# A change to a kernel

A Trainium2 kernel in Tile. Each change is traced through the code before it is run; then its result is given, and at the end why.

## The inputs

From the reference program:

~~~python
kernel_name = 'mk_adj_preln_d2_adj_1024_c7a37e'
def setup_inputs(seed: int = 0):
    np.random.seed(seed)
    _w = jnp.asarray
    def _rec_inputs():
        import jax
        import jax.numpy as jnp
        _gk = jax.random.key(seed)
        x = 7.22e-05 + 1 * jax.random.normal(jax.random.fold_in(_gk, 1), (2708, 1024), jnp.float32)
        _w = (1.0 + jnp.arange(2708, dtype=jnp.float32)) ** -0.5
        _w = _w / _w.mean()
        _pij = jnp.clip(0.0118168 * _w[:, None] * _w[None, :], 0.0, 1.0)
        _a = jax.random.uniform(jax.random.fold_in(_gk, 2), (2708, 2708)) < _pij
        adj = _a.astype(jnp.int32)
        return x, adj
    x, adj = _rec_inputs()
    def _L0_gnn_setup():
        import jax, jax.numpy as jnp
        import numpy as np
        N, D, O = (8192, 1024, 1024)
        key = jax.random.key(seed)
        ks = jax.random.split(key, 6)
        s = 1.0 / np.sqrt(D)
        x = jax.random.normal(ks[0], (N, D), dtype=jnp.float32)
        adj = jax.random.randint(ks[1], (N, N), 0, 2, dtype=jnp.int32)
        Wf = jax.random.normal(ks[2], (D, D), dtype=jnp.float32) * s
        Wg = jax.random.normal(ks[3], (D, D), dtype=jnp.float32) * s
        W = jax.random.normal(ks[4], (D, O), dtype=jnp.float32) * s
        bf = jnp.zeros((D,), dtype=jnp.float32)
        bg = jnp.zeros((D,), dtype=jnp.float32)
        bW = jnp.zeros((O,), dtype=jnp.float32)
        return {'x': x, 'adj': adj, 'Wf': Wf, 'bf': bf, 'Wg': Wg, 'bg': bg, 'W': W, 'bW': bW}
    _L0_gnn_all = _L0_gnn_setup()
    _L0_gnn_in = {k: v for k, v in _L0_gnn_all.items() if k in ('Wf', 'bf', 'Wg', 'bg', 'W', 'bW', )}
    del _L0_gnn_all
    def _L1_gnn_setup():
        import jax, jax.numpy as jnp
        import numpy as np
        N = 8192
        F_IN = 1024
        F_OUT = 1024
        ALPHA = 0.2
        NEG_INF = -9000000000000000.0
        key = jax.random.key(seed)
        k0, k1, k2, k3, k4 = jax.random.split(key, 5)
        input = jax.random.normal(k0, (N, F_IN), dtype=jnp.float32)
        W = jax.random.normal(k1, (F_IN, F_OUT), dtype=jnp.float32) * np.sqrt(2.0 / (F_IN + F_OUT)).astype(np.float32)
        a1 = jax.random.normal(k2, (F_OUT, 1), dtype=jnp.float32) * 0.05
        a2 = jax.random.normal(k3, (F_OUT, 1), dtype=jnp.float32) * 0.05
        adj = jax.random.randint(k4, (N, N), 0, 2, dtype=jnp.int32)
        return {'input': input, 'adj': adj, 'W': W, 'a1': a1, 'a2': a2}
    _L1_gnn_all = _L1_gnn_setup()
    _L1_gnn_in = {k: v for k, v in _L1_gnn_all.items() if k in ('W', 'a1', 'a2', )}
    del _L1_gnn_all
    return {
        "x": x,
        "adj": adj,
        "L0_gnn_Wf": _L0_gnn_in["Wf"],
        "L0_gnn_bf": _L0_gnn_in["bf"],
        "L0_gnn_Wg": _L0_gnn_in["Wg"],
        "L0_gnn_bg": _L0_gnn_in["bg"],
        "L0_gnn_W": _L0_gnn_in["W"],
        "L0_gnn_bW": _L0_gnn_in["bW"],
        "L1_gnn_W": _L1_gnn_in["W"],
        "L1_gnn_a1": _L1_gnn_in["a1"],
        "L1_gnn_a2": _L1_gnn_in["a2"],
    }
~~~

## The kernel

This version passes the check below. Parts that the changes do not touch are left out, as marked.

~~~python
from contextlib import ExitStack
import concourse.bass as bass
import concourse.tile as tile
from concourse import mybir
from concourse.masks import make_identity
from concourse._compat import with_exitstack
FP = mybir.dt.float32
BF = mybir.dt.bfloat16
I32 = mybir.dt.int32
AF = mybir.ActivationFunctionType
OP = mybir.AluOpType
AX = mybir.AxisListType
BIG = 2.0 ** 100
EPS = 1e-5
ALPHA = 0.2
P = 128
W = 512
B32 = 32
M1, M5, M6, M7, M3, M2, M4 = range(7)
BY_SCORES = (M1, M6, M5, M2, M7, M3, M4)
class InOrder:
    class Engine:
        def __init__(self, owner, engine):
            self.owner, self.engine = owner, engine
        def __getattr__(self, name):
            f = getattr(self.engine, name)
            def issue(*a, **k):
                i = f(*a, **k)
                return self.owner.tc.keep_in_program_order(i) if self.owner.hold else i
            return issue
    def __init__(self, tc):
        self.tc, self.nc, self.hold = tc, tc.nc, False
        self.vector = self.Engine(self, tc.nc.vector)
    def __getattr__(self, name):
        return getattr(self.nc, name)
# ... lines 36 to 51 left out
):
    nc = InOrder(tc)
    N, D = x.shape
    NC = D // P
    NH = NC // 2
    NP = N // W
    NM = P // 2
    NY = N - NP * W - P
# ... lines 60 to 62 left out
    F = W // P
    MONO, TINY = F * NP, F * NP + 1
    NT = TINY + 1
# ... lines 66 to 74 left out
    NCOL = sum(len(q) for q in pieces)
    HALF = first_col[1] + F
    col_of = {t: first_col[p] + i for p in reversed(range(NP)) for i, (t, _) in enumerate(pieces[p])}
    pairs = [(t, t + 1) for t in range(0, MONO, 2)]
    NQ = len(pairs)
    pair_of = {t: (t // 2, t % 2) for t in range(MONO)}
    LEFT = NQ
    units = pairs + [(MONO, TINY)]
    order_of_units = [(q, k) for k in range(2) for q in range(NQ)] + [(LEFT, 0), (LEFT, 1)]
    WX, HX = width[0], width[0] // 2
    consts = ctx.enter_context(tc.tile_pool(name="consts", bufs=1))
    slots = ctx.enter_context(tc.tile_pool(name="slots", bufs=54))
    strm = ctx.enter_context(tc.tile_pool(name="strm", bufs=12))
    gts = ctx.enter_context(tc.tile_pool(name="gts", bufs=1))
    stats = ctx.enter_context(tc.tile_pool(name="stats", bufs=4))
    psum = ctx.enter_context(tc.tile_pool(name="psum", bufs=8, space=bass.MemoryType.PSUM))
    dram = ctx.enter_context(tc.tile_pool(name="dram", bufs=1, space=bass.MemoryType.DRAM))
    def slot(name, shape=(P, WX), dt=FP):
        return slots.tile(list(shape), dt, tag="slot", name=name)
    def stream(name, shape=(P, D), dt=FP):
        return strm.tile(list(shape), dt, tag="strm", name=name)
    def in_16(o, i):
        n = o.shape[0]
        k = n // 16 * 16
        return [(o, i)] if n in (k, 1) or not k or i.shape[0] != n else [(o[:k], i[:k]), (o[k:], i[k:])]
    def load(o, i):
        for a, b in in_16(o, i):
            tc.keep_in_program_order(nc.sync.dma_start(a, b))
    def store(o, i):
        for a, b in in_16(o, i):
            nc.gpsimd.dma_start(a, b)
    def bank(name, shape=(P, W), dt=FP):
        return psum.tile(list(shape), dt, tag="bank", name=name)
    def both(name):
        return [gts.tile([P, NH * WX], FP, tag=f"gt{e}", name=f"{name}{e}") for e in range(2)]
    hs_d = [dram.tile([P, 8, NH, P], FP, name=f"hs_d{q}") for q in range(NQ)]
    groups = [[q, q + 1] for q in range(0, NQ, 2)]
    group_of = {q: (i, j) for i, g in enumerate(groups) for j, q in enumerate(g)}
    assert sorted(group_of) == list(range(NQ))
    hg_d = [[dram.tile([P, 7, len(g), W], FP, name=f"hg{l}_d{i}") for i, g in enumerate(groups)] for l in range(2)]
    hsl_d = dram.tile([P, 2, NH, P], FP, name="hsl_d")
    hgl_d = [dram.tile([P, 2, W + P], FP, name=f"hgl{l}_d") for l in range(2)]
    md_d = dram.tile([P, 7, NH, W], FP, name="md_d")
    wt_d = [dram.tile([P, 4, NH, W], FP, name=f"wt{l}_d") for l in range(2)]
    mk_d = [dram.tile([P, NQ + 1, 2, width[p]], BF, name=f"mk_d{p}") for p in range(NP)]
    x1_d = [dram.tile([P if t < TINY else NY, D], FP, name=f"x1_d{t}") for t in range(NT)]
    ident = consts.tile([P, P], FP, name="ident")
    make_identity(nc, ident)
    eps = consts.tile([P, 1], FP, name="eps")
    nc.vector.memset(eps, EPS)
    ones = consts.tile([P, P], FP, name="ones")
    nc.vector.memset(ones, 1.0)
    tinyT = consts.tile([P, 2, NH, B32], FP, name="tinyT")
    carry = consts.tile([P, 2, NH, P], FP, name="carry")
    flip = [0]
    def copy(o, i):
        flip[0] ^= 1
        (nc.vector.tensor_copy if flip[0] else nc.scalar.copy)(o, i)
    later, credit = [], [0.0]
    def put(us, go, fetch=None, takes_psum=False, ready=None):
        later.append([us, fetch, go, takes_psum, ready])
    def one():
        for it in later[:2]:
            if it[1]:
                it[1]()
                it[1] = None
        us, _, go = later.pop(0)[:3]
        go()
        return us
    def behind(us, psum_free=False):
        credit[0] = min(credit[0] + us, 2 * us)
        while later and credit[0] > 0 and (psum_free or not later[0][3]) and (not later[0][4] or later[0][4]()):
            credit[0] -= one()
    def flush():
        while later:
            one()
    wab = [consts.tile([P, D], FP, name=f"wab{k}") for k in range(2)]
    def row_to_all(v, t):
        load(t, bass.AP(tensor=v.tensor, offset=v.offset, ap=[[0, P], [1, D]]))
        return t
    junk = consts.tile([P, W], BF, name="junk")
    def dot(o, a, b, more=0.0):
        n = o.shape[0]
        part = stats.tile([P, 2], FP, name="part")
        for e in range(2):
            nc.vector.scalar_tensor_tensor(junk[:n], a[e], 1.0, b[e], op0=OP.mult, op1=OP.mult, accum_out=part[:n, e:e + 1])
        nc.vector.scalar_tensor_tensor(o, part[:n, 0:1], more, part[:n, 1:2], op0=OP.add, op1=OP.add)
    def halves(t):
        return [t[:, e * W:(e + 1) * W] for e in range(2)]
    def row_halves(name, from_stream=False):
        return halves(stream(name)) if from_stream else [slot(name)[:, :W] for _ in range(2)]
    def spread(o, cols):
        at = 0
        for g in range(0, len(cols), 4):
            ps = bank("sp_ps")
            w = 0
            for cl in cols[g:g + 4]:
                n = cl.shape[0]
                nc.tensor.transpose(ps[:, w:w + n], cl.to_broadcast([n, P]), ident[:n, :n])
                w += n
            copy(o[:, at:at + w], ps[:, :w])
            at += w
    def add(o, a, b):
        nc.vector.tensor_tensor(o, a, b, OP.add)
    def sub(o, a, b):
        nc.vector.tensor_tensor(o, a, b, OP.subtract)
    def columns_of(p, col):
        return [col[:n, i:i + 1] for i, (_, n) in enumerate(pieces[p])]
    def load_rows_of(t, o, a):
        for e in range(2):
            if t == TINY:
                nc.gpsimd.memset(o[e], 0.0)
            for ps, r in places[t]:
                load(o[e][ps], a[r:r + ps.stop - ps.start, e * W:(e + 1) * W])
    def by_quarters(a, r, e):
        return [(slice(B32 * g, B32 * g + NY), a[r:r + NY, e * W + g * P:e * W + (g + 1) * P]) for g in range(P // B32)]
    of_rows = {}
    def moments(t):
        n = t[0].shape[0]
        st = stats.tile([P, 2, 6], FP, name="bn")
        for e in range(2):
            nc.vector.bn_stats(st[:n, e], t[e])
        mv = stats.tile([P, 2], FP, name="mv")
        nc.vector.bn_aggr(mv[:n], st[:n].rearrange("p a b -> p (a b)"))
        rs = stats.tile([P, 2], FP, name="rs")
        nc.scalar.activation(rs[:n, :1], mv[:n, 1:2], AF.Sqrt, bias=eps[:n])
        of_rows[id(t)] = mv, rs
    def normalize(t, into=None):
        n = t[0].shape[0]
        if id(t) not in of_rows:
            moments(t)
        mv, rs = of_rows.pop(id(t))
        nc.vector.reciprocal(rs[:n, :1], rs[:n, :1])
        nc.vector.tensor_scalar(rs[:n, 1:], mv[:n, :1], rs[:n, :1], -1.0, op0=OP.mult, op1=OP.mult)
        for e in range(2):
            nc.scalar.activation((into or t)[e], t[e], AF.Relu, bias=rs[:n, 1:], scale=rs[:n, :1])
    def left_h(l, hm, ht):
        for e in range(2):
            store(hgl_d[l][:, e, :W], hm[e])
            for d in range(NH):
                g = slice(B32 * d, B32 * (d + 1))
                store(hgl_d[l][g, e, W:], ht[e][g, d * P:(d + 1) * P])
    def pair_h(l, q, ha, hb):
        n = P
        on = nc.vector if l else nc.gpsimd
        g1, g2 = stream("g1", (P, 2, W)), stream("g2", (P, 2, W))
        s1, s2, s3, s4 = g1[:n, 0], g1[:n, 1], g2[:n, 0], g2[:n, 1]
        on.tensor_tensor(s1, ha[1], hb[1], OP.add)
        on.tensor_tensor(s2, s1, ha[0], OP.subtract)
        on.tensor_tensor(s3, ha[0], ha[1], OP.subtract)
        on.tensor_tensor(s4, hb[0], s2, OP.subtract)
        i, j = group_of[q]
        for m, h in ((M1, ha[0]), (M2, hb[0]), (M4, hb[1])):
            store(hg_d[l][i][:n, m, j], h)
        store(hg_d[l][i][:n, M5:M6 + 1, j], g1[:n])
        store(hg_d[l][i][:n, M7:M3 + 1, j], g2[:n])
    u = consts.tile([P, NC], FP, name="u")
    v = consts.tile([P, NC], FP, name="v")
    c0 = consts.tile([P, 1], FP, name="c0")
    r_ = consts.tile([P, NCOL], FP, name="r")
    vb = [None, None]
    made, turned_tiles = set(), set()
    def make_pairs():
        xs, hT = {}, {}
        def fetch(q):
            xs[q] = []
            for t in units[q]:
                xs[q].append(row_halves("x"))
                load_rows_of(t, xs[q][-1], x)
        def norms(q):
            for k in range(2):
                normalize(xs[q][k])
        def rows(q):
            left_h(0, *xs[q]) if q == LEFT else pair_h(0, q, *xs[q])
        def turned(q, k, e):
            t = units[q][k]
            ps = bank("h_ps", (P, NH, P))
            for c in range(NH):
                nc.tensor.transpose(ps[:, c, :], xs[q][k][e][:, c * P:(c + 1) * P], ident)
            for i, (s, n) in enumerate(pieces[0]):
                if s == t:
                    o = first_h[e].rearrange("p (c i) -> p c i", c=NH)[:, :, i * P:i * P + n]
                    nc.vector.tensor_copy(o, ps[:, :, :n])
            return ps
        def transposes(q):
            if q == LEFT:
                two = stream("hsl", (P, 2, NH, P))
                for e in range(2):
                    nc.scalar.copy(two[:, e], turned(q, 0, e))
                    nc.scalar.copy(tinyT[:, e], turned(q, 1, e)[:, :, :B32])
                store(hsl_d.rearrange("p e c j -> p (e c j)"), two.rearrange("p e c j -> p (e c j)"))
            else:
                ts = [stream("hsT", (P, 2, NH, P)) for _ in range(4)]
                hT[q] = ts, lambda i: ts[i // 2][:, i % 2]
                for k, e, i in ((0, 0, 0), (0, 1, 3), (1, 0, 7), (1, 1, 6)):
                    nc.scalar.copy(hT[q][1](i), turned(q, k, e))
            turned_tiles.update(units[q])
        def sums(q):
            if q == LEFT:
                return
            ts, i = hT.pop(q)
            at = {m: i(k) for k, m in enumerate(BY_SCORES)}
            add(at[M5], i(7), at[M4])
            sub(at[M6], at[M5], at[M1])
            sub(at[M7], at[M1], i(7))
            sub(at[M3], at[M2], at[M6])
            for g, t in enumerate(ts):
                store(hs_d[q][:, 2 * g:2 * g + 2].rearrange("p m c j -> p (m c j)"), t.rearrange("p m c j -> p (m c j)"))
        def dots(q):
            for k, t in enumerate(units[q]):
                c = col_of[t]
                dot(r_[:, c:c + 1], xs[q][k], [vb[e][:, :W] for e in range(2)], c0)
                if t == MONO:
                    nc.gpsimd.dma_start(r_[:NM, HALF:HALF + 1], r_[NM:, c:c + 1])
        def drop(q, what):
            seen.setdefault(q, set()).add(what)
            if len(seen[q]) == 2:
                xs.pop(q)
        def last(q):
            sums(q)
            drop(q, "sums")
            made.add(q)
        def bias(q):
            dots(q)
            drop(q, "dots")
        seen = {}
        put_norms = lambda q: put(4.2, lambda: norms(q), lambda: fetch(q))
        put_rows = lambda q: put(0.5, lambda: rows(q))
        put_dots = lambda q: put(3.2, lambda: bias(q), ready=lambda: vb[0] is not None)
        todo = [0, 1, LEFT] + list(range(2, NQ))
        put_norms(todo[0])
        for i, q in enumerate(todo):
            if i + 1 < len(todo):
                put_norms(todo[i + 1])
            put_rows(q)
            put(0.5, lambda q=q: transposes(q), takes_psum=True)
            if i > 1:
                put_dots(q)
            put(2.7 if q != LEFT else 0.0, lambda q=q: last(q))
            if i == 1:
                put_dots(todo[0])
                put_dots(todo[1])
    def make_until(q):
        while min(q, NQ - 1) not in made:
            one()
    def load_rows(w, c, name):
        t = stream(name)
        load(t, w[c * P:(c + 1) * P, :])
        return t
    wgT, wfT, M, m_left = [None, None], {}, {}, {}
    def fetch_wg(b):
        return [load_rows(wg, 4 * b + i, "wg") for i in range(4)]
    def transposed_wg(b, ws):
        wgT[b] = [slot(f"wgT{c}_{b}")[:, :W] for c in range(NC)]
        turn = lambda ps, c, i: nc.tensor.transpose(ps[:, i * P:(i + 1) * P], ws[i][:, c * P:(c + 1) * P], ident)
        if b == 0:
            ps = [bank("wT_ps") for _ in range(NC)]
            for i in range(4):
                for c in range(NC):
                    turn(ps[c], c, i)
            for c in range(NC):
                copy(wgT[b][c], ps[c])
            return
        for c in range(NC):
            ps = bank("wT_ps")
            for i in range(4):
                turn(ps, c, i)
            nc.scalar.copy(wgT[b][c], ps)
    def bias_of_g(i, ws):
        dot(u[:, i:i + 1], halves(ws[i % 4]), halves(bfb))
    def transposed_wf(a):
        wt = rows_of_wf.pop(a)
        wfT[a] = [slot(f"wfT{a}_{e}", (P, NH, P)) for e in range(2)]
        for e in range(2):
            ps = bank("wT_ps", (P, NH, P))
            for c in range(NH):
                nc.tensor.transpose(ps[:, c, :], wt[:, e * W + c * P:e * W + (c + 1) * P], ident)
            nc.scalar.copy(wfT[a][e], ps)
        dot(v[:, a:a + 1], halves(wt), halves(bgb))
    def side_of_q(m, k, s):
        m_left[m, k] = s
        store(md_d[:, m, k, :], s)
    def half_row_of_M(a, b):
        ps = bank("M_ps")
        for c in range(NC):
            nc.tensor.matmul(ps, wfT[a][c // NH][:, c % NH, :], wgT[b][c], start=(c == 0), stop=(c == NC - 1))
        M[a, b] = slot(f"M{a}_{b}")[:, :W]
        nc.scalar.copy(M[a, b], ps)
        if b == 0:
            side_of_q(M1 if a < NH else M2, a % NH, M[a, b])
    def left_of_q(k):
        a11, a12, a21, a22 = M.pop((k, 0)), M.pop((k + NH, 0)), M.pop((k, 1)), M.pop((k + NH, 1))
        s1, s2, s4 = (slot(f"ms{i}")[:, :W] for i in range(3))
        add(s1, a21, a22)
        side_of_q(M5, k, s1)
        sub(s2, s1, a11)
        side_of_q(M6, k, s2)
        sub(s4, a12, s2)
        side_of_q(M3, k, s4)
        sub(a21, a11, a21)
        side_of_q(M7, k, a21)
        side_of_q(M4, k, a22)
# ... lines 377 to 382 left out
    later[0][1]()
    later[0][1] = None
    bfb = row_to_all(bf, wab[0])
    transposed_wg(0, ws)
# ... lines 387 to 402 left out
    for k in range(NH):
        for a in (k, k + NH):
            half_row_of_M(a, 1)
            wfT.pop(a)
            behind(5.5, True)
        left_of_q(k)
    while not turned_tiles.issuperset(t for t, _ in pieces[0]):
        one()
    picks = []
    for name, gs in (("pick_lo", (0, 1)), ("pick_hi", (0, 2, 3))):
        t = consts.tile([P, P], FP, name=name)
# ... lines 414 to 419 left out
        picks.append(t)
    def accumulate(left, right, K, h, order, then, evict, name, prepare={}, rate=0.0, by_k=False, more={}):
        acc = {}
        at = {M1: "x", M2: "x", M5: "y", M3: "y", M6: "z", M7: "z", M4: "v" if by_k else "z"}
        for m in order:
            start = at[m] not in acc
            if start:
                acc[at[m]] = [bank(f"{name}{at[m]}{d}") for d in range(NH)]
            ps = [t[:, :h] for t in acc[at[m]]]
            for k, d in ([(k, d) for k in range(K) for d in range(NH)] if by_k else
                         [(k, d) for d in range(NH) for k in range(K)]):
                nc.tensor.matmul(ps[d], left(m, k, d), right(m, k), start=(start and k == 0),
                                 stop=(k == K - 1 and m not in more), skip_group_check=True)
                if by_k and d == NH - 1 and k % 3 == 2:
                    behind(rate)
                if by_k and d == NH - 1 and k == K // 2 and (m, k) in more:
                    more[m, k]()
                if not by_k and k == K - 1:
                    evict[m](d, ps[d])
                    behind(rate)
            if by_k:
                if m in more:
                    more[m](ps)
                for d in range(NH):
                    evict[m](d, ps[d])
                behind(rate)
            if m in prepare:
                prepare[m]()
            if m in then:
                then[m]()
    def in_pairs(name):
        return [slot(f"{name}_{g}", (P, 2, HX)) for g in range(2)]
    def project_q(p, then={}):
        w = width[p]
        h = w // 2
        R = first_h if p == 0 else both("hT")
        lo, hi = (t.rearrange("p (c i) -> p c i", c=NH) for t in R)
        o = 0
        for t, n in pieces[p]:
            if p == 0:
                break
            for e, side in enumerate((lo, hi)):
                s = side[:, :, o:o + n]
                if t == TINY:
                    nc.scalar.copy(s, tinyT[:, e, :, :NY])
                elif t == MONO:
                    load(s, hsl_d[:, e, :, NM:])
                else:
# ... lines 468 to 474 left out
        def second():
            for g in range(2):
                sub(lo[:, 2 * g:2 * g + 2, :h], hi[:, 2 * g:2 * g + 2, h:w], T1[g][:, :, :h])
        def fourth():
            sub(hi[:, :, :h], hi[:, :, :h], lo[:, :, :h])
        B = [in_pairs(f"B{m}") for m in range(7)]
        m1, m15, u2 = in_pairs("m1"), in_pairs("m15"), in_pairs("u2")
        part = lambda t, d: t[d // 2][:, d % 2, :h]
        L = {}
        def left(m, k, d):
            if m not in L:
                L.clear()
                if p == 0:
                    L[m] = [m_left.pop((m, k)) for k in range(NH)]
                else:
                    two = [stream(f"md{m}", (P, 2, W)) for _ in range(2)]
                    for g in range(2):
                        load(two[g], md_d[:, m, 2 * g:2 * g + 2, :])
                    L[m] = [two[k // 2][:, k % 2] for k in range(NH)]
            return L[m][k][:, d * P:(d + 1) * P]
        def right(m, k):
            return {M1: lo[:, k, :h], M2: hi[:, k, :h], M3: hi[:, k, h:w], M5: T1[k // 2][:, k % 2, :h],
                    M6: lo[:, k, :h], M7: lo[:, k, h:w], M4: hi[:, k, :h]}[m]
        def plus(o, a, bias, b):
            nc.vector.scalar_tensor_tensor(o, a, bias, b, op0=OP.add, op1=OP.add)
        def sides(m):
            for g in range(2):
                i = lambda t: t[g][:, :, :h]
                if m == M3:
                    sub(i(B[M5]), i(u2), i(B[M1]))
                elif m == M7:
                    sub(i(B[M6]), i(B[M3]), i(B[M5]))
                    sub(i(B[M7]), i(B[M3]), i(u2))
                else:
                    sub(i(B[M4]), i(B[M2]), i(B[M6]))
# ... lines 510 to 517 left out
        accumulate(left, right, NH, h, (M1, M2, M5, M6, M3, M7, M4), then, evict, "q",
                   {M1: second, M2: fourth, M3: lambda: sides(M3), M7: lambda: sides(M7), M4: lambda: sides(M4)},
                   rate=1.2 if p == 0 else 1.5)
        return B
    mk_sb = {}
    def mask_maker(p):
        r0, w = base[p], width[p]
        NG, NB = P // B32, W // B32
        tail = -(-(w - W) // B32)
        raw, neg = {}, {}
        def columns(q):
            if q < LEFT:
                return [[start_of_tile(t) + P * g for g in range(NG)] for t in pairs[q]]
            return [[base[g // 2] + W + g % 2 * B32 for g in range(NG)], [base[2] + W] * NG]
        def fetch(q):
            a = stream("adj_i", (P, NB, 2, B32), I32)
            b = slot("adj_t", (P, tail, 2, B32), I32) if tail else None
            raw[q] = a, b
            c0, c1 = columns(q)
            def square_rows(t, blocks, g, k, r, j, n):
                load(t[B32 * g:B32 * (g + 1), :, k] if k is not None else
                     t[B32 * g:B32 * (g + 1)].rearrange("p b k c -> p b (k c)"),
                     adj[r:r + blocks * B32, j:j + n].rearrange("(b r) j -> r b j", r=B32))
            for t, blocks, r in ((a, NB, r0), (b, tail, r0 + W)):
                for g in range(NG if t is not None else 0):
                    if q < LEFT:
                        square_rows(t, blocks, g, None, r, c0[g], 2 * B32)
                    else:
                        for k, c in enumerate((c0, c1)):
                            square_rows(t, blocks, g, k, r, c[g], B32)
        def convert(q):
            a, b = raw.pop(q)
            neg[q] = []
            for t, blocks in ((a, NB), (b, tail)):
                if t is not None:
                    m = slot("nm", (P, 2, blocks, B32), BF)
                    nc.vector.tensor_scalar(m, t.rearrange("p b k c -> p k b c"), 0.0, -BIG, op0=OP.is_le, op1=OP.mult)
                    neg[q].append(m)
        def turn(q, k):
            if k == 0:
                mk_sb[p, q] = slot("mask", (P, 2, WX), BF)
            mk = mk_sb[p, q]
            m = neg[q]
            nc.vector.transpose(mk[:, k, :W].rearrange("p (s g r) -> p g s r", s=F, g=NG),
                                m[0][:, k].rearrange("p (g s) c -> p g s c", g=NG))
            if tail:
                nc.vector.transpose(mk[:, k, W:W + tail * B32].rearrange("p (b r) -> p b r", r=B32), m[1][:, k])
            if k == 1:
                neg.pop(q)
                store(mk_d[p][:, q], mk[:, :, :w])
        return fetch, convert, turn
    makers = [mask_maker(p) for p in range(NP)]
    def first_masks(p, step):
        fetch, convert, turn = makers[p]
        if step == 0:
            fetch(0)
            fetch(1)
        elif step == 1:
            convert(0)
        else:
            turn(0, 0)
            turn(0, 1)
    def load_mask(p, q, k):
        mt = slot("maskl", (P, WX), BF)
        w = width[p]
        load(mt[:, :w], mk_d[p][:, q, k, :])
        return mt
    def column_max(p, acc, between=None):
        m = stats.tile([P, 5], FP, name="mcol")
# ... lines 587 to 599 left out
    def inverse_sums(p, acc):
        w = width[p]
        r = slot("rr")
        for o in range(0, w, w // 2):
            ps = bank("sum_ps")[:, :w // 2]
            nc.tensor.matmul(ps, ones, acc[:, o:o + w // 2], start=True, stop=True)
            nc.vector.reciprocal(r[:, o:o + w // 2], ps)
        return r
    exps, LAG = [0], 2
    def exps_until(n):
        while exps[0] < n:
            one()
    def total(p, sm, s, n, start):
        w = width[p]
        if start:
            nc.vector.tensor_copy(sm[:, :w], s[:, :w])
        else:
            add(sm[:n, :w], sm[:n, :w], s[:n, :w])
    def aggregate(l, p, S, sm, then={}, rate=3.0):
        w = width[p]
        h = w // 2
        lo, hi = slice(0, h), slice(h, w)
        T1 = [slot("T1", (P, 2, HX)) for _ in range((NQ + 1) // 2)]
        t1 = lambda q: T1[q // 2][:, q % 2, :h]
        wa_ = lambda q: S[pairs[q][0]]
        wb_ = lambda q: S[pairs[q][1]]
        exps_until(NQ)
        for q in range(NQ):
            sub(t1(q), wa_(q)[:, hi], wa_(q)[:, lo])
        def second():
            exps_until(2 * NQ + 2 + LAG)
            for q in range(NQ):
                sub(wa_(q)[:, hi], wb_(q)[:, hi], wa_(q)[:, hi])
            for q in range(NQ):
                sub(wa_(q)[:, lo], wb_(q)[:, hi], t1(q))
        def fourth():
            for q in range(NQ):
                sub(wb_(q)[:, lo], wb_(q)[:, lo], wa_(q)[:, lo])
        hc = {}
        def left(m, q, d):
            i, j = group_of[q]
            if (m, i) not in hc:
                hc[m, i] = stream("hc", (P, 2, W))
                load(hc[m, i], hg_d[l][i][:, m])
            return hc[m, i][:, j, d * P:(d + 1) * P]
        def left_over(ps, e, s, start=False):
            two = stream("hl", (P, W + P))
            load(two, hgl_d[l][:, e])
            for d in range(NH):
                nc.tensor.matmul(ps[d], two[:, d * P:(d + 1) * P], S[MONO][:, s], start=start, stop=False,
                                 skip_group_check=True)
            for d in range(NH):
                g = slice(B32 * d, B32 * d + NY)
                nc.tensor.matmul(ps[d], two[g, W:], S[TINY][g, s], start=False, stop=True, skip_group_check=True)
        def into_m15():
            ps = [bank(f"gw{d}")[:, :h] for d in range(NH)]
            left_over(ps, 1, hi, True)
            for d in range(NH):
                add(get("m15", d), ps[d], get("m15", d))
        def right(m, q):
            if m == M5:
                return t1(q)
            s = wa_(q) if m in (M1, M6, M7) else wb_(q)
            return s[:, hi if m in (M3, M7) else lo]
        G = [None, None]
        tmp = {}
        part = lambda t, d: t[d // 2][:, d % 2, :h]
        def g(e, d, s):
            if G[0] is None:
                G[:] = both("gT")
            return G[e].rearrange("p (c i) -> p c i", c=NH)[:, d, s]
        def get(name, d):
            if name not in tmp:
                tmp[name] = in_pairs(name)
            return part(tmp[name], d)
# ... lines 675 to 682 left out
        of = lambda e, s: G[e].rearrange("p (c i) -> p c i", c=NH)[:, :, s]
        by = lambda s, k: inverse[0][:, s].rearrange("p (o i) -> p o i", o=1).to_broadcast([P, NH, k])
        def scale():
            for e, s, k in ((0, slice(0, w), w), (1, hi, h)):
                nc.gpsimd.tensor_tensor(of(e, s), of(e, s), by(s, k), OP.mult)
        accumulate(left, right, NQ, h, (M1, M5, M2, M6, M3, M7, M4), then, evict, "g",
                   {M5: second, M2: fourth, M3: lambda: inverse.append(inverse_sums(p, sm)), M7: scale}, rate=rate,
                   by_k=True, more={M2: lambda ps: left_over(ps, 0, lo), M3: lambda ps: left_over(ps, 0, hi),
                                    M4: lambda ps: left_over(ps, 1, lo), (M7, NQ // 2): into_m15})
        nc.vector.tensor_tensor(of(1, lo), of(1, lo), by(lo, h), OP.mult)
        return [t.rearrange("p (c i) -> p c i", c=NH) for t in G]
    w_in = [w0, w1]
    def right_of_W(l, k, los, his):
        b11, b12, b21, b22 = los[:, :W], los[:, W:], his[:, :W], his[:, W:]
        t1 = slot("wT1")[:, :W]
        sub(t1, b12, b11)
        sub(b12, b22, b12)
        sub(b22, b22, t1)
        sub(b21, b21, b22)
        for i, s in enumerate((t1, b22, b12, b21)):
            store(wt_d[l][:, i, k, :], s)
    def load_W(l, m):
        ts = [stream("w", (P, 2, W)) for _ in range(2)]
        for g, t in enumerate(ts):
            if m in (M1, M2, M3):
                r, c = (2 * g * P, 0) if m == M1 else ((2 * g + NH) * P, 0 if m == M2 else W)
                load(t, w_in[l][r:r + 2 * P, c:c + W].rearrange("(k p) o -> p k o", p=P))
            else:
                load(t, wt_d[l][:, {M5: 0, M6: 1, M7: 2, M4: 3}[m], 2 * g:2 * g + 2, :])
        return [ts[k // 2][:, k % 2] for k in range(NH)]
    def project(l, p, G, finish, then={}, by_pair=False, rate=2.0):
        col = lambda i: [t[:, :, i * P:(i + 1) * P] for t in G]
        todo = [(full(p)[i], full(p)[i + 1], col(i), col(i + 1)) for i in range(0, F, 2)]
# ... lines 716 to 724 left out
        start_of([t for g in todo for t in g[:2]] + ([other] if other else []))
        lefts = []
        for ta, tb, (a11, a12), (a21, a22) in todo:
            s = [slot(f"ps{i}", (P, NH, P)) for i in range(4)]
# ... lines 729 to 731 left out
            sub(s[3], a12, s[1])
            lefts.append({M1: a11, M2: a12, M5: s[0], M6: s[1], M7: s[2], M3: s[3], M4: a22})
        acc1 = {}
        def for_other(m, w_):
# ... lines 736 to 739 left out
            for k in range(NH):
# ... lines 741 to 744 left out
                for g in range(P // B32):
                    nc.tensor.matmul(ps[B32 * g:B32 * (g + 1)], G[e][:, k, W:W + B32], w_[k][:, g * P:(g + 1) * P],
                                     start=(start and k == 0), stop=(k == NH - 1), skip_group_check=True)
            t = acc1.setdefault("t", slot("pt1"))[:, :ps.shape[1]] if m != M2 else None
            if m == M1:
                nc.scalar.copy(t, ps)
            elif m == M2:
                finish(other, 0, ps)
            elif m == M3:
                add(t, ps, t)
                finish(other, 1, t)
        copy1 = nc.vector.tensor_copy if by_pair and l == 0 else nc.scalar.copy
        for group, left in (zip([[t] for t in todo], [[t] for t in lefts]) if by_pair else [(todo, lefts)]):
            acc, tmp = {}, {}
            for m in (M1, M2, M5, M6, M3, M7, M4):
                start = m in (M1, M5, M6)
                w_ = ws.pop(m) if m in ws else load_W(l, m)
                which = "x" if m in (M1, M2) else "y" if m in (M5, M3) else "z"
                for i, (ta, tb, _, _) in enumerate(group):
# ... lines 764 to 773 left out
                    if m == M1:
                        copy1(t(M1), ps)
                    elif m == M2:
                        finish(ta, 0, ps)
                    elif o is None:
                        add(t(m), ps, t(M1))
                    elif join is None:
                        add(t(o), ps, t(o))
                        finish(tb if m != M3 else ta, 0 if m == M4 else 1, t(o))
                    else:
                        finish(tb if m != M3 else ta, 0 if m == M4 else 1, ps)
                    if join and m == M6:
                        join(tb, 1, t(M5))
                        join(ta, 1, t(M6))
                        join(tb, 0, t(M1))
                    behind(rate)
                if other and m in (M1, M2, M5, M3):
                    for_other(m, w_)
                if m in then:
                    then.pop(m)()
    wa = consts.tile([P, 2, NC], FP, name="wa")
    f = [consts.tile([P, n], FP, name=f"f{k}") for k, n in enumerate((NCOL, NT))]
    f2s = consts.tile([P, NT], FP, name="f2s")
    for k in range(2):
        nc.vector.memset(f[k], 0.0)
    def prepare_W():
        ab, rows = [], {}
        def fetch(l, k):
            if l == 1 and not ab:
                for k2, a in enumerate((a1, a2)):
                    row_to_all(a, wab[k2])
                ab.extend(halves(t) for t in wab)
            rows[l, k] = [load_rows(w_in[l], c, "w_rows") for c in (k, k + NH)]
        def go(l, k):
            two = rows.pop((l, k))
            if l == 1:
                for i, c in enumerate((k, k + NH)):
                    for j in range(2):
                        dot(wa[:, j, c:c + 1], halves(two[i]), ab[j])
            right_of_W(l, k, *two)
        for l in range(2):
            for k in range(NH):
                put(2.7 if l == 0 else 8.0, lambda l=l, k=k: go(l, k), lambda l=l, k=k: fetch(l, k))
    def spread_wa():
        for k in range(2):
            spread(wab[k], [wa[:, k, c:c + 1] for c in range(NC)])
    known = set()
    mx = [None] * NP
    def once(q, k):
        return NY if units[q][k] == TINY else P
    def raise_max(p, q, k, mk):
        w, n = width[p], once(q, k)
        if mx[p] is None:
            mx[p] = slot(f"mx{p}")
            nc.gpsimd.memset(mx[p], -2 * BIG)
        t = units[q][k]
        nc.vector.scalar_tensor_tensor(mx[p][:n, :w], mk[:n], f[1][:n, t:t + 1], mx[p][:n, :w], op0=OP.add, op1=OP.max)
    def put_max(p, q):
        for k in range(2):
            mk = []
            put(0.7, lambda k=k, mk=mk: raise_max(p, q, k, mk[0][:, :width[p]]),
                lambda k=k, mk=mk: mk.append(load_mask(p, q, k)))
    def scores(p, B):
        w = width[p]
        h = w // 2
        lo, hi = slice(0, h), slice(h, w)
        fetch, convert, turn = makers[p]
        rb = slot("rb")
        spread(rb, columns_of(p, r_[:, first_col[p]:]))
        acc = slot("acc")
        S = [None] * NT
        rate = (0.6, 1.0, 0.65, 0.65, 0.65)[p]
        lefts = {}
        def product(q, m, ps, start):
            n, i = P, BY_SCORES.index(m)
            if i % 2 == 0:
                t = stream("As", (P, 2, NH, P))
                lefts[q] = t
                k = min(2, 7 - i)
                load(t[:, :k].rearrange("p m c j -> p (m c j)"),
                     hs_d[q][:, i:i + k].rearrange("p m c j -> p (m c j)"))
            for c in range(NH):
                nc.tensor.matmul(ps[:n, :h], lefts[q][:, i % 2, c, :n], B[m][c // 2][:, c % 2, :h],
                                 start=(start and c == 0), stop=(c == NH - 1), skip_group_check=True)
        def finish(q, s, k):
            n, mk = once(q, k), mk_sb[p, q]
            nc.vector.scalar_tensor_tensor(s[:, :w], s[:, :w], 0.0, mk[:, k, :w], op0=OP.max, op1=OP.add)
            if q == 0 and k == 0:
                nc.vector.tensor_copy(acc[:, :w], s[:, :w])
            else:
                nc.vector.tensor_tensor(acc[:n, :w], acc[:n, :w], s[:n, :w], OP.max)
            if q in known:
                raise_max(p, q, k, mk[:n, k, :w])
        def last(q, sb, Z, m1):
            n = P
            product(q, M4, Z, False)
            add(sb[:n, lo], Z[:n, :h], m1[:n, lo])
            finish(q, sb, 1)
            mk_sb.pop((p, q))
            behind(rate, True)
        nc.hold = True
        left_over = None
        for q in range(NQ):
            n = P
            make_until(q + 2)
            if q + 2 <= LEFT:
                fetch(q + 2)
            sa, sb = slot("Sa"), slot("Sb")
            S[pairs[q][0]], S[pairs[q][1]] = sa, sb
            X, Y, Z = (bank(f"s{k}") for k in "xyz")
            m1, t = slot("sm1"), slot("st")
            product(q, M1, X, True)
            for s in (lo, hi):
                add(m1[:n, s], X[:n, :h], rb[:n, s])
            if left_over:
                left_over()
            product(q, M6, Z, True)
            add(t[:n, lo], Z[:n, :h], m1[:n, hi])
            behind(rate, True)
            product(q, M5, Y, True)
            add(t[:n, hi], Y[:n, :h], m1[:n, hi])
            if q + 1 <= LEFT:
                convert(q + 1)
            behind(rate, True)
            product(q, M2, X, False)
            add(sa[:n, lo], X[:n, :h], rb[:n, lo])
            if q + 1 <= LEFT:
                turn(q + 1, 0)
            behind(rate, True)
            product(q, M7, Z, False)
            add(sb[:n, hi], Z[:n, :h], t[:n, hi])
            if q + 1 <= LEFT:
                turn(q + 1, 1)
            behind(rate, True)
            product(q, M3, Y, False)
            add(sa[:n, hi], Y[:n, :h], t[:n, lo])
            finish(q, sa, 0)
            behind(2 * rate, True)
            left_over = lambda q=q, sb=sb, Z=Z, m1=m1: last(q, sb, Z, m1)
        sm, st = slot("Sa"), slot("Sb")
        S[MONO], S[TINY] = sm, st
        X, Y, Z = (bank(f"s{k}") for k in "xyz")
        m1, zs = slot("sm1"), slot("sz")
        t = stream("As", (P, 2, NH, P))
        load(t.rearrange("p e c j -> p (e c j)"), hsl_d.rearrange("p e c j -> p (e c j)"))
        def part(ps, e, m, start):
            for c in range(NH):
                nc.tensor.matmul(ps[:, :h], t[:, e, c], B[m][c // 2][:, c % 2, :h], start=(start and c == 0),
                                 stop=(c == NH - 1), skip_group_check=True)
        part(X, 0, M1, True)
# ... lines 924 to 929 left out
        nc.scalar.copy(zs[:, :h], Z[:, :h])
        part(X, 1, M2, False)
        add(sm[:, lo], X[:, :h], rb[:, lo])
        behind(rate, True)
        part(Y, 0, M5, True)
        part(Y, 1, M3, False)
        add(sm[:, hi], Y[:, :h], m1[:, hi])
        finish(LEFT, sm, 0)
        for s, pick in zip((lo, hi), picks):
            V = bank("sv")
            nc.tensor.matmul(V[:, :h], pick, zs[:, :h], start=True, stop=True)
            add(st[:, s], V[:, :h], rb[:, s])
        finish(LEFT, st, 1)
        mk_sb.pop((p, LEFT))
        behind(rate, True)
        nc.hold = False
        return S, acc
    def softmax(p, S, m):
# ... lines 948 to 950 left out
        def step(q, k):
            s = S[units[q][k]]
            sub(s[:, :w], s[:, :w], mb[:, :w])
            nc.scalar.activation(s[:, :w], s[:, :w], AF.Exp)
        order = order_of_units
        exps[0] = 0
        def go(i):
            if i < len(order):
                step(*order[i])
            if i >= LAG:
                q, k = order[i - LAG]
                total(p, sm, S[units[q][k]], once(q, k), i == LAG)
            exps[0] += 1
        later[:0] = [[1.4, None, (lambda i=i: go(i)), False, None] for i in range(len(order) + LAG)]
        return sm
    def shifts1(p, between=None):
# ... lines 967 to 969 left out
        z, m, c, d = (stats.tile([P, 5], FP, name=nm)[:, :k] for nm in ("z", "m1", "none", "m2"))
        nc.vector.tensor_add(z, f1, top)
        nc.vector.tensor_scalar(c, top, -BIG / 2, None, op0=OP.is_ge)
        nc.vector.tensor_scalar(d, top, -BIG / 2, -BIG, op0=OP.is_lt, op1=OP.mult)
        nc.vector.scalar_tensor_tensor(m, z, ALPHA, z, op0=OP.mult, op1=OP.max)
# ... lines 975 to 980 left out
    def rows_done(t, xt):
        done_rows[t] = xt
        def dots(k):
            c = t if k else col_of[t]
            dot(f[k][:, c:c + 1], done_rows[t], halves(wab[k]))
            if k == 1:
                nc.vector.tensor_scalar(f2s[:, t:t + 1], f[1][:, t:t + 1], ALPHA, None, op0=OP.mult)
            elif t == MONO:
                nc.gpsimd.dma_start(f[0][:NM, HALF:HALF + 1], f[0][NM:, c:c + 1])
        q, k = pair_of.get(t, (LEFT, t - MONO))
        mine = units[q]
        whole = all(s in done_rows for s in mine)
        if panel_of[t] == NP - 1:
            done_rows[t] = row_halves("h_last")
            normalize(xt, done_rows[t])
            if whole and q == NQ - 1:
                tc.keep_in_program_order(nc.scalar.activation(stats.tile([P, 1], FP, name="warm"), eps, AF.Exp))
# ... lines 998 to 1000 left out
            if whole:
                if q == NQ - 1:
                    got["zm"] = shifts1(0, lambda: pair_h(1, q, *(done_rows[s] for s in pairs[q])))
                else:
# ... lines 1005 to 1008 left out
        def met():
            known.add(q)
            for p in range(NP):
                if generated[p] > q:
                    put_max(p, q)
        put(1.5, lambda: moments(xt))
        put(0.5, lambda: normalize(xt))
        put(1.6, lambda: dots(0))
        put(1.6, lambda: dots(1))
        if whole and q == LEFT:
            put(0.0, lambda: left_h(1, *(done_rows[s] for s in mine)))
            put(0.0, met)
        elif whole:
            put(2.7, lambda: pair_h(1, q, *(done_rows[s] for s in pairs[q])))
            put(0.0, met)
    def halves_of_tiny(name):
        t = slot(name)[:, :2 * P].rearrange("p (e j) -> p e j", e=2)
        nc.gpsimd.memset(t, 0.0)
        return [t[:, e] for e in range(2)]
    def bias_of_W(o, n, k):
        return bass.AP(tensor=bw.tensor, offset=bw.offset + o, ap=[[0, n], [1, k]])
    def finish0(p):
        xs, seen = {}, {}
        def start(ts):
            for t in ts:
                if p == NP - 1:
                    first_mask[t] = load_mask(0, *pair_of[t])
# ... lines 1036 to 1047 left out
        def go(t, e, c):
            add(xs[t][e], c, xs[t][e])
            if t == TINY:
                for ps, o in by_quarters(x1_d[t], 0, e):
                    store(o, xs[t][e][ps])
            else:
                store(x1_d[t][:, e * W:(e + 1) * W], xs[t][e])
            seen[t] = seen.get(t, 0) + 1
            if seen[t] == 2 and t == TINY:
                put(0.5, lambda: rows_of_tiny())
            elif seen[t] == 2:
                rows_done(t, xs[t])
        def rows_of_tiny():
            xs[TINY] = row_halves("x_res")
            for e in range(2):
                nc.gpsimd.memset(xs[TINY][e], 0.0)
                for ps, _ in places[TINY]:
                    nc.gpsimd.dma_start(xs[TINY][e][ps], x1_d[TINY][:, e * W:(e + 1) * W])
            rows_done(TINY, xs[TINY])
        def join(t, e, c):
            add(xs[t][e], xs[t][e], c)
# ... lines 1069 to 1071 left out
    before, spreaded = {}, []
    def scores_before():
        w = width[0]
        f1b = slot("f1b")
        def go(q, mk):
            n, t = P, pairs[q][0]
            before[t] = slot("P")
            s = before[t][:n, :w]
            nc.scalar.activation(s, f1b[:n, :w], AF.Identity, bias=f2s[:n, t:t + 1], scale=ALPHA)
            nc.vector.scalar_tensor_tensor(s, f1b[:n, :w], f[1][:n, t:t + 1], s, op0=OP.add, op1=OP.max)
            add(s, s, mk[0][:n, :w])
        spread(f1b, columns_of(0, f[0][:, first_col[0]:]))
        for q in range(NQ):
            if panel_of[pairs[q][0]] < NP - 1 and panel_of[pairs[q][1]] < NP - 1:
                mk = []
                put(1.8, lambda q=q, mk=mk: go(q, mk), lambda q=q, mk=mk: mk.append(load_mask(0, q, 0)))
    def take_max(p):
        got["m"] = column_max(p, got["acc"])
    def take_softmax(p):
        got["sm"] = softmax(p, got["S"], got["m"])
    B = project_q(0, {M1: lambda: first_masks(0, 0), M2: lambda: first_masks(0, 1), M7: lambda: first_masks(0, 2)})
    G = {}
    for p in range(NP):
        got["S"], got["acc"] = scores(p, B)
        generated[p] = NQ + 1
        S = got["S"]
        hooks = {M1: lambda p=p: take_max(p), M2: lambda p=p: take_softmax(p)}
        if p + 1 < NP:
            B = project_q(p + 1, hooks)
        else:
            project(0, p - 1, G.pop(p - 1), finish0(p - 1), hooks)
            scores_before()
        then = {M5: prepare_W} if p == 0 else {}
# ... lines 1105 to 1112 left out
        if p < NP - 2:
            project(0, p, G.pop(p), finish0(p), {M1: lambda p=p: first_masks(p + 1, 0),
                                                 M5: lambda p=p: first_masks(p + 1, 1),
                                                 M7: lambda p=p: first_masks(p + 1, 2)})
    flush()
    project(0, NP - 1, G.pop(NP - 1), finish0(NP - 1), by_pair=True, rate=0.0)
    def weights1(p, z, m, shift):
        w = width[p]
        ub, vb1, sm = slot("ub"), slot("vb1"), slot("sm")
        def spreads():
            spread(ub, columns_of(p, z))
            spread(vb1, columns_of(p, m))
# ... lines 1125 to 1129 left out
        S = [None] * NT
        order = order_of_units
        exps[0] = 0
        def go(i, mk):
            if i < len(order):
                q, k = order[i]
                n, t = P, units[q][k]
                if p == 0 and t in before:
                    S[t] = before.pop(t)
                    s = S[t][:n, :w]
                    sub(s, s, mb[:n, :w])
                else:
                    if p == 0 and not spreaded:
                        spreads()
                        spreaded.append(True)
# ... lines 1145 to 1155 left out
        for i in range(len(order) + LAG):
            mk = []
            front.append([2.1, (lambda i=i, mk=mk: mk.append(load_mask(p, *order[i])))
                          if i < len(order) and not (p == 0 and units[order[i][0]][order[i][1]] in before) else None,
                          (lambda i=i, mk=mk: go(i, mk)), False, None])
        later[:0] = front
        return S, sm
    def finish1(p):
        xs = {}
        def start(ts):
            for t in ts:
                if t == TINY:
                    xs[t] = halves_of_tiny("x1_res")
                    for e in range(2):
                        for ps, i in by_quarters(x1_d[t], 0, e):
                            load(xs[t][e][ps], i)
                    continue
                xs[t] = row_halves("x1_res", p < NP - 1)
                for e in range(2):
                    load(xs[t][e], x1_d[t][:, e * W:(e + 1) * W])
        def go(t, e, c):
            o = slot("o")[:, :c.shape[1]]
            nc.scalar.activation(o, c, AF.Relu)
            add(xs[t][e], xs[t][e], o)
            if t == TINY:
                for ps, to in by_quarters(out, places[t][0][1], e):
                    store(to, xs[t][e][ps])
                return
            for ps, r in places[t]:
                store(out[r:r + ps.stop - ps.start, e * W:(e + 1) * W], xs[t][e][ps])
        return start, None, go
    def take_shifts(p):
        flush()
        got["zm"] = shifts1(p)
    def take_weights(p):
        got["P"] = weights1(p, *got["zm"])
    take_weights(0)
    for p in range(NP):
        S, sm = got["P"]
        then = {}
        if p + 1 < NP:
            then = {M3: lambda p=p: take_shifts(p + 1), M7: lambda p=p: take_weights(p + 1)}
        g = aggregate(1, p, S, sm, then, rate=4.0)
        project(1, p, g, finish1(p), by_pair=(p == NP - 1), rate=1.7)
_INS = ["x", "adj", "L0_gnn_Wf", "L0_gnn_bf", "L0_gnn_Wg", "L0_gnn_bg", "L0_gnn_W", "L0_gnn_bW",
        "L1_gnn_W", "L1_gnn_a1", "L1_gnn_a2"]
_OUTS = [((2708, 1024), "float32")]
def kernel(**inputs):
# ... lines 1204 to 1210 left out
    for name in _INS:
        a = _np.ascontiguousarray(inputs[name])
        arrays[f"in_{name}_dram"] = a
        args.append(nc.dram_tensor(f"in_{name}_dram", a.shape, _mybir.dt.from_np(a.dtype), kind="ExternalInput").ap())
    for i, (shape, dtype) in enumerate(_OUTS):
        dt = _mybir.dt.from_np(_np.dtype(dtype))
        args.append(nc.dram_tensor(f"out_{i}_dram", shape, dt, kind="ExternalOutput").ap())
# ... lines 1218 to 1223 left out
~~~

## The check

Each version is built for the chip and then run in the instruction-level simulator with its race detector on. The run must end, and the outputs must be finite and agree with the reference within bounds. A version can fail by a data race, a semaphore race, a deadlock, NaN or inf, wrong values, a read of memory that it has not written, or a refusal by the build. The simulator fills memory that was never written with NaN and refuses most reads of bytes that still belong to an earlier tile. Tile gives a tile its slot at its first write; tiles of one tag take their slots in the order in which the code first writes them, while other ready work may be reordered; a deadlock over slots is found when the kernel is built.

## Change 1, to the kernel above

~~~diff
--- before.py
+++ after.py
@@ -233,7 +233,9 @@
     c0 = consts.tile([P, 1], FP, name="c0")
     r_ = consts.tile([P, NCOL], FP, name="r")
     vb = [None, None]
+    in_scores = [False]
     made, turned_tiles = set(), set()
+    fresh = {}
     def make_pairs():
         xs, hT = {}, {}
         def fetch(q):
@@ -273,6 +275,8 @@
             if q == LEFT:
                 return
             ts, i = hT.pop(q)
+            if in_scores[0]:
+                fresh[q] = ts
             at = {m: i(k) for k, m in enumerate(BY_SCORES)}
             add(at[M5], i(7), at[M4])
             sub(at[M6], at[M5], at[M1])
@@ -842,11 +846,13 @@
         spread(rb, columns_of(p, r_[:, first_col[p]:]))
         acc = slot("acc")
         S = [None] * NT
-        rate = (0.6, 1.0, 0.65, 0.65, 0.65)[p]
+        rates = (0.6, 1.0, 0.65, 0.65, 0.65)
         lefts = {}
         def product(q, m, ps, start):
             n, i = P, BY_SCORES.index(m)
-            if i % 2 == 0:
+            if q in fresh:
+                lefts[q] = fresh[q][i // 2]
+            elif i % 2 == 0:
                 t = stream("As", (P, 2, NH, P))
                 lefts[q] = t
                 k = min(2, 7 - i)
@@ -870,12 +876,14 @@
             add(sb[:n, lo], Z[:n, :h], m1[:n, lo])
             finish(q, sb, 1)
             mk_sb.pop((p, q))
+            fresh.pop(q, None)
             behind(rate, True)
-        nc.hold = True
+        nc.hold = in_scores[0] = True
         left_over = None
         for q in range(NQ):
             n = P
-            make_until(q + 2)
+            make_until(q + 1)
+            rate = 1.7 if NQ - 1 not in made else rates[p]
             if q + 2 <= LEFT:
                 fetch(q + 2)
             sa, sb = slot("Sa"), slot("Sb")
~~~

### Trace

1. Hunks in order.
 - New list `in_scores` and dict `fresh`, Python names only.
 - `sums` keeps a pair's four `hsT` tiles (tag "strm", 12 slots) in `fresh[q]` once `in_scores[0]` is set.
 - The tuple of rates is renamed `rates`.
 - `product` reads `fresh[q][i // 2]` instead of loading an "As" tile from `hs_d`.
 - `last` pops `fresh`.
 - `in_scores[0]` is set together with `nc.hold`.
 - `make_until(q + 2)` becomes `make_until(q + 1)`, and `rate` becomes 1.7 until pair 9 is made.

2. Sizes. N = 2708 gives NP = 5, NY = 20, F = 4, MONO = 20, TINY = 21, NQ = 10 and LEFT = 10. The order of making is 0, 1, LEFT, 2 to 9.

3. Does a fresh tile hold the data that the product expects? `sums` maps `at` by BY_SCORES: M1 0, M6 1, M5 2, M2 3, M7 4, M3 5, M4 6. `store(hs_d[q][:, 2 * g:2 * g + 2]...)` writes tile g to indices 2g and 2g+1. `product` takes tile `i // 2`, half `i % 2`, so the indices agree. Every index from 0 to 6 is written by `transposes` or `sums` before that pair is traced into a product, and Tile orders reader after writer. Values agree.

4. Is `fresh` stale for p > 0? `last` pops it, and later panels find no key and load from `hs_d`, which is still stored. Lines 924 to 929, where the last `left_over` may be called, are left out. `rate` is assigned in the loop before `behind` and before `last` reads it through the closure. No name is undefined on the printed lines.

5. Does `make_until(q + 1)` leave pair q unmade? At iteration q, pair q+1 is already made, so pair q is as well. `generated`, `known` and the masks do not use the moved bound. Closed.

6. Slots are next. Formerly an `hsT` tile ended with its store. Now it lasts until its last product: tile 0 until M6, tile 1 until M2, tile 2 until M3, tile 3 until M4. Two fresh pairs take 8 of 12 slots. Each `fetch` adds an `adj_i` tile that lives until `convert` one iteration later. `pair_h` adds g1 and g2, and "As" tiles are still needed for pairs made before `scores`.

7. First-write order inside a pair: `transposes` writes indices 0, 3, 7, 6, so tiles 0, 1 and 3 come first. Tile 2 is first written by `sub(at[M7], ...)` on the vector engine. Vector work is held in program order in `scores`, so a vector instruction waiting for a slot stops all later vector work. Matmuls are not held and can run ahead while their banks and inputs allow.

8. How far has making gone before `scores`? `dots` waits for `vb`, whose assignment lies in left-out lines and must precede the first use. The visible loop over k then calls `behind(5.5, True)` eight times, a budget of about 44. From dots(0) through last(2) the costs are 3.2 + 3.2 + 4.2 + 0.5 + 0.5 + 3.2 + 0 + 4.2 + 0.5 + 0.5 + 3.2 + 2.7 = 25.9, and through last(3) 37. If `vb` is set before that loop, pairs 2 and 3, perhaps part of 4, are made with `in_scores` false and are not fresh. If it is set after, making stops at `transposes(2)`, since `project_q(0)` calls `behind` without `psum_free`.

9. Pace. One iteration calls `behind` with 1.7 four times, 3.4 once and 1.7 in `last`: 11.9. One pair costs 4.2 + 0.5 + 0.5 + 3.2 + 2.7 = 11.1. Making therefore keeps up with use and gains, so the old lead is kept or grows; `make_until` is only a lower bound and nothing bounds it from above.

10. Late start, queue at `transposes(2)` with credit 2.4. sums(2) falls in iteration 0 and sums(3) in iteration 1. At the end of iteration 1 `transposes(4)` runs: pairs 2 and 3 hold 8, `adj_i`(3) holds 1, the new tiles 3: all 12. Then `adj_i`(4) and the "As" for M4 of pair 1 come next. Products M1, M6, M5 and M2 of pair 2 can run without later vector work, which frees two slots, just enough. Is the middle of the loop also survivable? By iteration 6, sums(9) follows M2: 2 + 4 + 4 + 1 + 4 = 15 needed, and only M3(6), M6(7) and M6(8) running ahead free three. It closes with no slot spare.

11. Early start, with pairs 2 to 4 already made and queue at `transposes(5)`. Iteration 0 makes pair 5, iteration 1 makes pair 6 and, at its end, transposes 7. Live: 4 + 4 + `adj_i`(3) 1 + three tiles of pair 7 = 12. Next in tag order are `adj_i`(4), the "As" for M1 of pair 2 and the "As" for M4 of pair 1. What can free a slot?
 - Pairs 5 and 6 are read by their products from iteration 5 on; their banks come after those of pairs 2 to 4, whose products need "As" tiles that stand later in the tag's order.
 - `adj_i`(3) is freed by `convert(3)`, vector work after `last(1)`, which waits for that same "As" tile.
 - Pair 7's tiles wait for its own `sums`, later vector work.
 Nothing frees a slot. The cycle is closed: "As" waits for a slot, the slot for later products or vector work, and that work for "As".

12. Is this a race or stale read instead? A held slot is granted only on release, and Tile inserts the waits, so a shortage whose cycle is closed appears as a deadlock when the kernel is built. PSUM demand is unchanged. The Trainium skill does not say how far the scheduler looks ahead.

13. Weighing. The values are right and names are defined. The fault is lifetime: fresh tiles in a 12-slot tag with in-order first writes and held vector work. The late start fits with zero slack; the early start, which the printed budget of 44 favours, deadlocks. `vb`'s line is left out, so some doubt remains. The forecast is a deadlock over "strm" slots at build.

Verdict before the run: it deadlocks (chance of passing: 36 in 100).

### Result

The version deadlocked.

~~~text
DeadlockException: Deadlock detected!
Tile mcol_10773 (needed by I-10774, InstMemset from kernel.py::28) is waiting for a slot of tag 'mcol' (without tag= or offset=, a tile's tag is its name) of pool 'stats' (bufs=4); all of that tag's slots are held by mcol_2869, mcol_5045, mcol_7095, mcol_9178.
Tile adj_i_2020 (needed by I-2022, InstDMACopy from kernel.py::102) is waiting for a slot of tag 'strm' of pool 'strm' (bufs=12); all of that tag's slots are held by adj_i_1848, hsT_1679, hsT_1680, hsT_1681, hsT_1682, hsT_1812, hsT_1813, hsT_1814, hsT_1815, hsT_1984, hsT_1985, hsT_1987.
If the tiles on a line above must be live at the same time, raise bufs= for their tag or give some of them another tag.
  line 1226, in kernel: with _tile.TileContext(nc) as tc:
~~~

## Why change 1 failed

Another version passed the same check. Against the failing version:

~~~diff
--- before.py
+++ after.py
@@ -233,7 +233,7 @@
     c0 = consts.tile([P, 1], FP, name="c0")
     r_ = consts.tile([P, NCOL], FP, name="r")
     vb = [None, None]
-    in_scores = [False]
+    in_scores, now = [False], [0]
     made, turned_tiles = set(), set()
     fresh = {}
     def make_pairs():
@@ -311,7 +311,8 @@
             if i + 1 < len(todo):
                 put_norms(todo[i + 1])
             put_rows(q)
-            put(0.5, lambda q=q: transposes(q), takes_psum=True)
+            put(0.5, lambda q=q: transposes(q), takes_psum=True,
+                ready=lambda q=q: not in_scores[0] or q == LEFT or q <= now[0] + 1)
             if i > 1:
                 put_dots(q)
             put(2.7 if q != LEFT else 0.0, lambda q=q: last(q))
@@ -881,7 +882,7 @@
         nc.hold = in_scores[0] = True
         left_over = None
         for q in range(NQ):
-            n = P
+            n, now[0] = P, q
             make_until(q + 1)
             rate = 1.7 if NQ - 1 not in made else rates[p]
             if q + 2 <= LEFT:
~~~

The change makes a pair's four `hsT` tiles live until `product` reads them, through `fresh[q] = ts`. Nothing in `make_pairs` stops the queue behind `behind(rate, True)` from turning further pairs. With `rate` 1.7 an iteration buys 11.9, a pair costs 11.1, so making keeps its lead.

The message shows the bill: four tiles each of two pairs, three of a third (the unlisted tile 1986 is the one first written later, by `sub(at[M7], ...)`), and one `adj_i`: 4 + 4 + 3 + 1 = 12, all slots of `strm`. `adj_i_2020` waits. By the order rule, an "As" tile later in that tag waits behind it. Likely, `last` of the previous pair needs that "As" for M4, and its vector work, kept in program order, stands before the `convert` that would free `adj_i_1848`. The message does not name the pairs. The `mcol` wait is likely a consequence.

The repair's `ready` lets `transposes(q)` run inside `scores` only when `q <= now[0] + 1`, so a third pair's tiles are not taken early. That removes the cause.

The deciding rule is that tiles of one tag are first written in code order. It comes from the stated check; the holders come from the message.

On a chip. The build stops while the instructions are being ordered, so no program exists and nothing reaches a chip.

The trace in hindsight. Step 11 decided it: its 4 + 4 + 1 + 3 = 12 and the waiting `adj_i` match the message exactly, and step 7 foresaw the late third tile. Step 11's start at `transposes(5)` follows from step 8's sums if `vb` is set before the loop and the queue then stands at `dots(0)`: the budget of 44 runs through `dots(4)`, at 45.4, and the `behind(rate)` calls of `project_q(0)` then run `last(4)`, `norms(6)` and `rows(5)` and stop at `transposes(5)`, which takes PSUM. The lines that set `vb` are left out, so that condition is not shown. Step 10's late start reaches the same twelve holders, so its finding that this start survives stays not run. The result settles that the build deadlocks over `strm`, not which pairs held it.

To carry over. When a change keeps tiles alive until a later consumer instead of a store, count the slots its producer queue can fill ahead, and see whether the next tile of that tag is what lets the consumer release them.
